# A change to a kernel

A Trainium2 kernel in raw Bass. Each change is traced through the code before it is run; then its result is given, and at the end why.

## The inputs

From the reference program:

~~~python
kernel_name = 'mk_vit_tower_d1_tok_img256_r4_03aa33'
~~~

The reference program's inputs, by name, type and shape:

~~~text
x: float32 [2, 64, 128, 64]
L0_tok_W: float32 [64, 1152]
L0_attn_W_in: float32 [64, 256]
L0_attn_conv_k: float32 [4, 128]
L0_attn_conv_b: float32 [128]
L0_attn_W_x: float32 [128, 144]
L0_attn_W_dt: float32 [16, 128]
L0_attn_b_dt: float32 [128]
L0_attn_A_log: float32 [128, 64]
L0_attn_D_param: float32 [128]
L0_attn_W_out: float32 [128, 64]
L0_ffn_route_id: int32 [64]
L0_ffn_Wi: float32 [128, 64]
L0_ffn_bi: float32 [128]
L0_ffn_Wr: float32 [2, 16, 128, 128]
L0_ffn_br: float32 [2, 16, 128]
L0_ffn_Ws: float32 [2, 1, 128, 128]
L0_ffn_bs: float32 [2, 1, 128]
L0_ffn_Wo: float32 [64, 128]
L0_ffn_bo: float32 [64]
~~~

## The kernel

This version passes the check below. Parts that the changes do not touch are left out, as marked.

~~~python
import concourse.bass as bass
from concourse import mybir
from contextlib import ExitStack
B, CH, T, V = 2, 64, 128, 64
PATCH, STRIDE = 16, 8
NP = T // STRIDE
L = V * NP
DM = 64
DI = 128
NS = 64
RK = 16
KC = 4
HID, NE, NL = 128, 16, 2
NG = 64
GT = B * L // NG
GB = NG // B
NF = PATCH // 2 + 1
RIF = 2 * NF
TL = 8
LR = L - TL
HL = L // 2
LN_EPS = 1e-5
E_EPS = 1e-12
ZERO_EXP = -110.0
C_ID, C_CC, C_IC, C_BD, C_DFT, C_IOTA, C_SHARED = 0, 128, 192, 320, 448, 512, 513
C_ALL = 514
def tower(nc, x, tok_w, w_in, conv_k, conv_b, w_x, w_dt, b_dt, a_log, d_par, w_out,
          route, wi, bi, wr, br, ws, bs, wo, bo, const, out):
    F32, I32, BF16 = mybir.dt.float32, mybir.dt.int32, mybir.dt.bfloat16
    ALU, ACT, AX = mybir.AluOpType, mybir.ActivationFunctionType, mybir.AxisListType
    ctx = ExitStack()
    with ctx:
        def sb(name, shape, dt=F32):
            return ctx.enter_context(nc.sbuf_tensor(name, shape, dt))
        def bc(ap, shape):
            return ap.broadcast_to(shape)
        def sem(name):
            return ctx.enter_context(nc.semaphore(name))
        cst = sb("cst", [128, C_ALL])
        xs = sb("xs", [128, B, NP, 4 * V])
        xlast = sb("xlast", [128, B, V])
# ... lines 42 to 44 left out
        wlast = sb("wlast", [128, 2 * DM])
# ... lines 46 to 56 left out
        A = sb("A", [128, NS])
# ... lines 58 to 70 left out
        wsh = sb("wsh", [HID, NL, HID])
        wrn = sb("wrn", [HID, NL, NE, HID])
        wexp = sb("wexp", [HID, NE, NL, HID])
# ... lines 74 to 83 left out
        warm = sb("warm", [128, 512], BF16)
# ... lines 85 to 98 left out
        def slot(b, k):
            return scr[:, b, k, :]
        ps = [[ctx.enter_context(nc.psum_tensor(f"ps{b}{p}", [128, L], F32)) for p in range(2)]
              for b in range(B)]
        def weff_to(h, odd):
            v = weff[64 * h:64 * h + 64, :, :, :].rearrange("p q a (k j e) -> p e (q a) k j", k=4, e=2)
            return v[:, odd]
        def weff_from(h, odd):
            v = ps[0][0][64 * odd:64 * odd + 64, 0:HL].rearrange("p (j k h r) -> p h r k j", k=4, h=2, r=8)
            return v[:, h]
        def at(b, c):
            return 2 * b + c + 1
        def back(b, c):
            return 2 * b + 2 - c
        def half(ap, c, n=L):
            return ap[:, HL * c:min(HL * c + HL, n)]
        names_load = ["s_const", "s_tokw", "s_attw", "s_convw", "s_wio", "s_bias", "s_ffnw", "s_route", "s_x00", "s_x01",
                      "s_x10", "s_x11", "s_ws", "s_wr0", "s_wr1", "s_wr2", "s_wr3"]
        ld = {n: sem(n) for n in names_load}
        s_weff_mm, s_weff, s_wlast = sem("s_weff_mm"), sem("s_weff"), sem("s_wlast")
        s_set, s_setx = sem("s_set"), sem("s_setx")
        s_wtr, s_wtrc = sem("s_wtr"), sem("s_wtrc")
        s_wd, s_wconv, s_onehot = sem("s_wd"), sem("s_wconv"), sem("s_onehot")
        s_prep = sem("s_prep")
        s_A, s_warm = sem("s_A"), sem("s_warm")
        s_tok, s_tokA, s_tokB = sem("s_tok"), sem("s_tokA"), sem("s_tokB")
        s_cc, s_sq, s_var, s_ln, s_rstd, s_xn = (sem(n) for n in
                                                 ["s_cc", "s_sq", "s_var", "s_ln", "s_rstd", "s_xn"])
        s_xc, s_res, s_u, s_gate = (sem(n) for n in ["s_xc", "s_res", "s_u", "s_gate"])
        s_dz, s_spl, s_dl, s_R, s_du, s_carry = (sem(n) for n in
                                                 ["s_dz", "s_spl", "s_dl", "s_R", "s_du", "s_carry"])
        s_safe, s_cnt, s_flag = sem("s_safe"), sem("s_cnt"), sem("s_flag")
        s_B0, s_C0, s_tl = sem("s_B0"), sem("s_C0"), sem("s_tl")
        s_w, s_E, s_rE, s_y0, s_argT, s_ET, s_rET, s_ysum, s_yg, s_tprod = (sem(n) for n in
            ["s_w", "s_E", "s_rE", "s_y0", "s_argT", "s_ET", "s_rET", "s_ysum", "s_yg", "s_tprod"])
        s_z2, s_h2, s_sq2, s_var2, s_ln2, s_rstd2, s_xn2 = (sem(n) for n in
            ["s_z2", "s_h2", "s_sq2", "s_var2", "s_ln2", "s_rstd2", "s_xn2"])
        s_wi, s_h1, s_l1, s_r1, s_l2, s_r2, s_resid, s_residc, s_fin, s_oc, s_out = (sem(n) for n in
            ["s_wi", "s_h1", "s_l1", "s_r1", "s_l2", "s_r2", "s_resid", "s_residc", "s_fin", "s_oc", "s_out"])
        s_t1, s_t1c, s_t2, s_t2c = (sem(n) for n in ["s_t1", "s_t1c", "s_t2", "s_t2c"])
        s_ex, s_exc4 = sem("s_ex"), sem("s_exc4")
        s_sel0 = sem("s_sel0")
        s_sel1 = [sem(f"s_sel1{b}") for b in range(B)]
        g_cp = [sem(f"g_cp{b}") for b in range(B)]
        g_E = [sem(f"g_E{b}") for b in range(B)]
        g_B = [sem(f"g_B{b}") for b in range(B)]
        g_w = [sem(f"g_w{b}") for b in range(B)]
        g_C = [sem(f"g_C{b}") for b in range(B)]
        g_L = [sem(f"g_L{b}") for b in range(B)]
        g_r = [sem(f"g_r{b}") for b in range(B)]
        g_v = [sem(f"g_v{b}") for b in range(B)]
        g_m = [sem(f"g_m{b}") for b in range(B)]
        g_y = [sem(f"g_y{b}") for b in range(B)]
        s_v, s_a, s_p = sem("s_v"), sem("s_a"), sem("s_p")
        ident = cst[:, C_ID:C_ID + 128]
        c_cc = cst[:, C_CC:C_CC + DM]
        c_bd = cst[:, C_BD:C_BD + 128]
# ... lines 156 to 158 left out
        def load_token_weights(queue, k):
            queue.dma_start(wt[RIF * k:RIF * k + RIF, :].rearrange("p (o c) -> p o c", c=CH),
                            tok_w[16 * k:16 * k + 16, :].rearrange("o (r c) -> r o c", r=RIF)).then_inc(ld["s_tokw"], 16)
        block = ctx.enter_context(nc.Block())
        @block.sync
        def _(sp):
            for k in range(2):
                load_token_weights(sp, k)
            for b in range(B):
                for k in range(2):
                    for h in range(b + 1):
                        sp.dma_start(xs[CH * h:CH * h + CH, b, 8 * k:8 * k + 8, :], x_v[b, h, :, 8 * k:8 * k + 8, :]
                                     ).then_inc(ld[f"s_x{b}{k}"], 16)
                for h in range(b + 1):
                    sp.dma_start(xlast[CH * h:CH * h + CH, b, :], x[b, :, T - 1, :]).then_inc(ld[f"s_x{b}1"], 16)
                if b == 0:
                    sp.dma_start(wsh[:, :, :], ws.rearrange("l s h d -> h (l s) d")).then_inc(ld["s_ws"], 16)
                    for k in range(2):
                        sp.dma_start(wi2[:, k, :], wi).then_inc(ld["s_wio"], 16)
                    sp.dma_start(won[:, :], wo).then_inc(ld["s_wio"], 16)
            for k in range(4):
                l, e = k // 2, NE // 2 * (k % 2)
                sp.dma_start(wrn[:, l, e:e + NE // 2, :], wr[l, e:e + NE // 2, :, :].rearrange("e h d -> h e d")
                             ).then_inc(ld[f"s_wr{k}"], 16)
            sp.wait_ge(s_exc4, 4)
            sp.wait_ge(ld["s_route"], 32)
            for b in range(B):
                with sp.Fori((2 * b + 1) * GB // 8, (2 * b + 2) * GB // 8) as i:
                    picked = [sp.value_load(rid[0:1, bass.ds(i * 4 + k, 1)], min_val=0, max_val=NE - 1) for k in range(4)]
                    for k in range(4):
                        sp.dma_start(wsel[:, bass.ds(i * 4 + k, 1), :, :], wexp[:, bass.ds(picked[k], 1), :, :]
                                     ).then_inc(s_sel1[b], 16)
            for b in range(B):
                for c in range(2):
                    sp.wait_ge(s_oc, at(b, c))
                    sp.dma_start(out[b, HL * c:HL * c + HL, :].rearrange("(p j) o -> p (j o)", j=4),
                                 half(slot(b, K0), c)[:, 0:4 * DM]).then_inc(s_out, 16)
            sp.wait_ge(s_out, 32 * B)
        @block.gpsimd
        def _(pool):
            def load(name, to, src):
                pool.dma_start(to, src).then_inc(ld[name], 16)
            for h in range(2):
                load("s_convw", w_in2[64 * h:64 * h + 64, :], w_in)
# ... lines 203 to 213 left out
            load("s_ffnw", bob[:, :], bo.rearrange("(p a) -> p a", a=1))
            pool.wait_ge(s_set, 1)
            for q in (0, 32, 64):
                load("s_bias", brest[q:q + NE, :, :], br.rearrange("l e h -> e l h"))
                load("s_bias", brest[q + NE:q + NE + 1, :, :], bs.rearrange("l s h -> s l h"))
            load("s_route", rid[:, :], route.rearrange("(a n) -> a n", a=1))
            load("s_route", ridb[:, :], route.rearrange("(a n) -> a n", a=1).broadcast_to([96, NG]))
            pool.memset(seg[:, :, :], 1.0).then_inc(s_p, 1)
            pool.wait_ge(s_p, 1)
            pool.memset(seg[:, :, 0:1], 0.0).then_inc(s_setx, 1)
            pool.memset(carry[:, :, :], 0.0).then_inc(s_setx, 1)
            steps = [1]
            def step(ins):
                ins.then_inc(s_p, 1)
                steps[0] += 1
                pool.wait_ge(s_p, steps[0])
            pool.wait_ge(ld["s_bias"], 96)
            step(pool.tensor_copy(bparts[:, :, :], brest[:, :, :]))
            for q, times in ((32, 1), (64, 2)):
                for _ in range(times):
                    step(pool.tensor_tensor(brest[q:q + 32], brest[q:q + 32], bparts[q:q + 32], ALU.subtract))
                    step(pool.tensor_copy(bparts[q:q + 32], brest[q:q + 32]))
            pool.wait_ge(s_exc4, 4)
            pool.wait_ge(ld["s_route"], 32)
            for b in range(B):
                pool.wait_ge(s_u, 2 * b + 2)
                pool.tensor_tensor(tprod[b].rearrange("p (t n) -> p t n", t=TL),
                                   bc(wx[:, RK:RK + 2 * NS].unsqueeze(1), [DI, TL, 2 * NS]),
                                   bc(u[b][:, LR:L].unsqueeze(2), [DI, TL, 2 * NS]), ALU.mult).then_inc(s_tprod, 1)
                with pool.Fori(2 * b * GB // 8, (2 * b + 1) * GB // 8) as i:
                    picked = [pool.value_load(rid[0:1, bass.ds(i * 4 + k, 1)], min_val=0, max_val=NE - 1) for k in range(4)]
                    for k in range(4):
                        pool.tensor_copy(wsel[:, bass.ds(i * 4 + k, 1), :, :], wexp[:, bass.ds(picked[k], 1), :, :]
                                         ).then_inc(s_sel0, 1)
        @block.scalar
        def _(act):
            act.dma_start(cst[:, :], const).then_inc(ld["s_const"], 16)
            for k in range(2, 4):
                load_token_weights(act, k)
            for k in range(2):
                act.dma_start(xs[CH:128, 0, 8 * k:8 * k + 8, :], x_v[0, 1, :, 8 * k:8 * k + 8, :]).then_inc(ld[f"s_x0{k}"], 16)
            act.dma_start(xlast[CH:128, 0, :], x[0, :, T - 1, :]).then_inc(ld["s_x01"], 16)
            steps = [0]
            def step(ins):
                ins.then_inc(s_a, 1)
                steps[0] += 1
                act.wait_ge(s_a, steps[0])
            def weights():
                act.wait_ge(s_weff_mm, 1)
                for h in range(2):
                    act.activation(weff_to(h, 0), weff_from(h, 0), ACT.Copy).then_inc(s_weff, 1)
            def decay_rates():
                act.wait_ge(ld["s_attw"], 96)
                step(act.activation(A[:, :], alog[:, :], ACT.Exp))
                act.activation(A[:, :], A[:, :], ACT.Copy, scale=-1.0).then_inc(s_A, 1)
            def tokens(b, c):
                to = tok[b][0:64, 1:].rearrange("p (v n) -> p n v", n=NP)
                act.wait_ge(s_tok, 3 * b + c + 1)
                act.activation(to[:, 8 * c:8 * c + 8, :], half(ps[b][0], c)[0:64, :].rearrange("p (n v) -> p n v", v=V),
                               ACT.Copy).then_inc(s_tokA, 1)
            def square(b, c):
                act.wait_ge(s_cc, at(b, c))
                act.activation(half(slot(b, K0), c), half(ps[b][1], c), ACT.Square).then_inc(s_sq, 1)
            def rstd(b, c):
                act.wait_ge(s_var, at(b, c))
                act.activation(half(slot(b, K1), c), half(ps[b][0], c), ACT.Ln, bias=ceps[:, 0:1]).then_inc(s_ln, 1)
                act.wait_ge(s_ln, at(b, c))
                act.activation(half(slot(b, K1), c), half(slot(b, K1), c), ACT.Exp, scale=-0.5).then_inc(s_rstd, 1)
            def swish(b):
                act.preload_act_table_set("silu_and_others")
                for c in range(2):
                    act.wait_ge(s_xc, at(b, c))
                    act.activation(half(u[b], c), half(ps[b][1], c), ACT.Silu, bias=cb[:, 0:1]).then_inc(s_u, 1)
                for c in range(2):
                    act.wait_ge(s_res, b + 1)
                    act.activation(half(gate[b], c), half(ps[b][0], c), ACT.Silu).then_inc(s_gate, 1)
                act.preload_act_table_set("natural_log_exp_and_others")
            def softplus(b, c):
                t = half(slot(b, K1), c)
                act.wait_ge(s_dz, back(b, c))
                step(act.activation(t, half(ps[b][1], c), ACT.Abs, bias=bdt[:, 0:1]))
                step(act.activation(t, t, ACT.Exp, scale=-1.0))
                act.activation(t, t, ACT.Ln, bias=1.0).then_inc(s_spl, 1)
            def decay(b, c):
                e, r = half(slot(b, K1), c, LR), half(rden[b], c, LR)
                act.wait_ge(s_R, back(b, c))
                act.activation(e, half(slot(b, K3), c, LR), ACT.Exp, scale=A[:, 0:1]).then_inc(s_E, 1)
                act.wait_ge(s_E, at(b, c))
                step(act.activation(r, e, ACT.Ln, bias=ceps[:, 1:2]))
                act.activation(r, r, ACT.Exp, scale=-1.0).then_inc(s_rE, 1)
            def tail_decay(b):
                e, r = xn[b][:, 0:NS * TL], rtail[b]
                act.wait_ge(s_argT, b + 1)
                act.activation(e, e, ACT.Exp).then_inc(s_ET, 1)
                act.wait_ge(s_ET, b + 1)
                step(act.activation(r, e, ACT.Ln, bias=ceps[:, 1:2]))
                act.activation(r, r, ACT.Exp, scale=-1.0).then_inc(s_rET, 1)
            def general(b):
                act.wait_ge(s_flag, b + 1)
                lanes = act.value_load(count[0:1, b:b + 1], min_val=0, max_val=128)
                with act.If(lanes < 128):
                    act.wait_ge(s_y0, 2 * b + 2)
                    with act.Fori(1, NS) as n:
                        act.wait_ge(g_y[b], n)
                        act.activation(wcur[:, 0:1], wx[:, bass.ds(n + RK, 1)], ACT.Copy).then_inc(g_cp[b], 1)
                        act.activation(wcur[:, 1:2], wx[:, bass.ds(n + RK + NS, 1)], ACT.Copy).then_inc(g_cp[b], 1)
                        act.activation(acur[:, 0:1], A[:, bass.ds(n, 1)], ACT.Copy).then_inc(g_cp[b], 1)
                        act.wait_ge(g_cp[b], n * 3)
                        act.activation(slot(b, K1)[:, 0:LR], slot(b, K3)[:, 0:LR], ACT.Exp, scale=acur[:, 0:1]
                                       ).then_inc(g_E[b], 1)
                        act.wait_ge(g_E[b], n)
                        act.activation(rden[b][:, :], slot(b, K1)[:, 0:LR], ACT.Ln, bias=ceps[:, 1:2]
                                       ).then_inc(g_L[b], 1)
                        act.wait_ge(g_L[b], n)
                        act.activation(rden[b][:, :], rden[b][:, :], ACT.Exp, scale=-1.0).then_inc(g_r[b], 1)
            def norm2(b, c):
                act.wait_ge(s_z2, at(b, c))
                act.activation(half(slot(b, K0), c)[64:128, :], half(ps[b][1], c)[64:128, :], ACT.Square).then_inc(s_sq2, 1)
                act.wait_ge(ld["s_ffnw"], 32)
                act.activation(half(h2[b], c)[0:DM, :], half(ps[b][1], c)[0:DM, :], ACT.Identity, bias=bob[:, 0:1]).then_inc(s_h2, 1)
            def rstd2(b, c):
                t = half(slot(b, K1), c)[64:128, :]
                act.wait_ge(s_var2, at(b, c))
                act.activation(t, half(ps[b][0], c)[64:128, :], ACT.Ln, bias=ceps[64:128, 0:1]).then_inc(s_ln2, 1)
                act.wait_ge(s_ln2, at(b, c))
                act.activation(t, t, ACT.Exp, scale=-0.5).then_inc(s_rstd2, 1)
            def relu_in(b, c):
                act.wait_ge(s_wi, at(b, c))
                act.activation(half(slot(b, K0), c), half(ps[b][1], c), ACT.Relu, bias=bib[:, 0:1]).then_inc(s_h1, 1)
            def relu(b, c, l):
                act.wait_ge(s_l1 if l == 0 else s_l2, at(b, c))
                act.activation(half(slot(b, K1), c), half(ps[b][0], c), ACT.Relu).then_inc(s_r1 if l == 0 else s_r2, 1)
            def residual_rows(b, c):
                act.wait_ge(s_resid, at(b, c))
                act.activation(half(slot(b, K0), c)[:, 0:4 * DM], half(ps[b][1], c)[:, 0:4 * DM], ACT.Copy
                               ).then_inc(s_residc, 1)
            act.preload_act_table_set("natural_log_exp_and_others")
            weights()
            tokens(0, 0)
            tokens(0, 1)
            act.wait_ge(s_set, 1)
            square(0, 0)
            square(0, 1)
            rstd(0, 0)
            rstd(0, 1)
            decay_rates()
            tokens(1, 0)
            act.wait_ge(ld["s_convw"], 80)
            swish(0)
            tokens(1, 1)
            softplus(0, 1)
            softplus(0, 0)
            decay(0, 0)
            decay(0, 1)
            tail_decay(0)
            square(1, 0)
            square(1, 1)
            rstd(1, 0)
            rstd(1, 1)
            general(0)
            swish(1)
            softplus(1, 1)
            softplus(1, 0)
            norm2(0, 0)
            norm2(0, 1)
            rstd2(0, 0)
            rstd2(0, 1)
            decay(1, 0)
            decay(1, 1)
            tail_decay(1)
            relu_in(0, 0)
            relu_in(0, 1)
            relu(0, 0, 0)
            relu(0, 1, 0)
            general(1)
# ... lines 389 to 403 left out
            residual_rows(1, 1)
        @block.tensor
        def _(pe):
            mm = nc.tensor.matmul
            def halves(pair, lhsT, rhs, n=L, start=True, stop=True):
                for c in range(0, n, 512):
                    last = mm(pair[:, c:min(c + 512, n)], lhsT, rhs[:, c:min(c + 512, n)], start=start, stop=stop)
                return last
            def token_weights():
                pe.wait_ge(ld["s_tokw"], 64)
                pe.wait_ge(ld["s_const"], 16)
                for j in range(DM // 8):
                    last = mm(ps[0][0][:, 64 * j:64 * j + 64], wt[:, 128 * j:128 * j + 128],
                              cst[0:4 * RIF, C_DFT:C_DFT + 4 * PATCH], start=True, stop=True)
                last.then_inc(s_weff_mm, 1)
            def tokens(b, k):
                if b == 0:
                    pe.wait_ge(s_weff, 4)
                pe.wait_ge(ld[f"s_x{b}{k}"], 32 + 32 * k)
                for q in range(4):
                    last = mm(half(ps[b][0], k), weff[:, q, :, :], xs[:, b, 8 * k:8 * k + 8, V * q:V * q + V],
                              start=q == 0, stop=q == 3)
                last.then_inc(s_tok, 1)
                if k == 1:
                    if b == 1:
                        pe.wait_ge(s_prep, 1)
                    pe.wait_ge(s_wlast, 1)
                    mm(ps[b][1][:, 0:V], wlast[:, :], xlast[:, b, :], start=True, stop=True).then_inc(s_tok, 1)
            def small_weights():
                pe.wait_ge(ld["s_attw"], 96)
                nc.tensor.transpose(ps[1][1][0:RK, 0:DI], wx[:, 0:RK], ident)
                pe.wait_ge(ld["s_wio"], 48)
                nc.tensor.transpose(ps[1][1][:, 128:128 + HID], wi2[:, :, :], ident)
                nc.tensor.transpose(ps[1][1][:, 256:256 + DM], won[:, :], cst[0:DM, C_ID:C_ID + DM])
                pe.wait_ge(ld["s_ws"], 16)
                for l in range(NL):
                    last = nc.tensor.transpose(ps[1][1][:, 512 + HID * l:512 + HID * l + HID], wsh[:, l, :], ident)
                last.then_inc(s_wtr, 1)
            def delta_weights():
                pe.wait_ge(s_wtrc, 1)
                mm(ps[1][1][:, 384:384 + DI], wxT[:, :], wdt[:, :], start=True, stop=True).then_inc(s_wd, 1)
            def centered(b, c):
                pe.wait_ge(s_tokA, 2 * b + 2)
                pe.wait_ge(s_tokB, 3 * b + 3)
                if b == 1:
                    pe.wait_ge(s_exc4, 4)
                for late in range(2):
                    last = mm(half(ps[b][1], c)[64 * late:64 * late + 64, :], c_cc,
                              tok[b][:, HL * c + 1 - late:HL * c + HL + 1 - late], start=True, stop=True)
                last.then_inc(s_cc, 1)
            def variance(b, c):
                pe.wait_ge(s_sq, at(b, c))
                mm(half(ps[b][0], c), c_bd, half(slot(b, K0), c), start=True, stop=True).then_inc(s_var, 1)
            def conv(b, c):
                pe.wait_ge(s_wconv, 1)
                pe.wait_ge(s_xn, at(b, c))
                to = HL * c
                mm(half(ps[b][1], c), w_conv[:, 1, :], xn[b][:, to + 2:to + 2 + HL], start=True, stop=False)
                mm(half(ps[b][1], c), w_conv[:, 0, :], xn[b][:, to:to + HL], start=False, stop=True).then_inc(s_xc, 1)
            def residual(b):
                pe.wait_ge(s_xn, 2 * b + 2)
                for c in range(2):
                    rows, first = slice(64 * (1 - c), 64 * (1 - c) + 64), HL * c + 3 - c
                    last = mm(half(ps[b][0], c), w_in2[rows, DI:2 * DI], xn[b][rows, first:first + HL],
                              start=True, stop=True)
                last.then_inc(s_res, 1)
            def delta(b, c):
                pe.wait_ge(s_prep, 1)
                pe.wait_ge(s_u, 2 * b + 2)
                mm(half(ps[b][1], c), wdelta[:, :], half(u[b], c), start=True, stop=True).then_inc(s_dz, 1)
            def first_state(b):
                for c in range(2):
                    pe.wait_ge(s_gate, at(b, c))
                    mm(half(ps[b][0], c, LR), bc(wx[:, RK:RK + 1], [DI, 128]), half(u[b], c, LR),
                       start=True, stop=True).then_inc(s_B0, 1)
            def first_state_c(b):
                pe.wait_ge(s_dl, 2 * b + 2)
                pe.wait_ge(s_flag, b + 1)
                for c in range(2):
                    mm(half(ps[b][1], c, LR), bc(wx[:, RK + NS:RK + NS + 1], [DI, 128]), half(u[b], c, LR),
                       start=True, stop=True).then_inc(s_C0, 1)
            def safe_lanes(b):
                pe.wait_ge(s_safe, b + 1)
                mm(ps[b][1][0:1, LR + 4:LR + 5], safe[:, b:b + 1], onecol[:, :], start=True, stop=True).then_inc(s_cnt, 1)
            def tail(b):
                pe.wait_ge(s_w, 2 * b + 2)
                pe.wait_ge(s_tprod, b + 1)
                for c in range(2):
                    last = mm(half(ps[b][0], c), ones, half(tprod[b], c), start=True, stop=True)
                last.then_inc(s_tl, 1)
            def general(b):
                pe.wait_ge(s_flag, b + 1)
                lanes = pe.value_load(count[0:1, b:b + 1], min_val=0, max_val=128)
                with pe.If(lanes < 128):
                    pe.wait_ge(s_y0, 2 * b + 2)
                    with pe.Fori(1, NS) as n:
                        pe.wait_ge(g_cp[b], n * 3)
                        pe.wait_ge(g_y[b], n)
                        halves(ps[b][1], bc(wcur[:, 0:1], [DI, 128]), u[b], LR).then_inc(g_B[b], 1)
                        pe.wait_ge(g_w[b], n)
                        halves(ps[b][1], bc(wcur[:, 1:2], [DI, 128]), u[b], LR).then_inc(g_C[b], 1)
            def attention_out(b, c):
                pe.wait_ge(s_ysum, b + 1)
                mm(half(ps[b][1], c), c_ic, tok[b][:, HL * c + 1:HL * c + 1 + HL], start=True, stop=False)
                pe.wait_ge(s_yg, at(b, c))
                mm(half(ps[b][1], c), wout[:, :, :], half(slot(b, K1), c), start=False, stop=True).then_inc(s_z2, 1)
            def variance2(b, c):
                pe.wait_ge(s_sq2, at(b, c))
                mm(half(ps[b][0], c)[64:128, :], c_bd[64:128, 64:128], half(slot(b, K0), c)[64:128, :],
                   start=True, stop=True).then_inc(s_var2, 1)
            def ffn_in(b, c):
                pe.wait_ge(s_h2, at(b, c))
                pe.wait_ge(s_xn2, at(b, c))
                mm(half(ps[b][1], c), wiT[64:128, :], half(slot(b, K2), c)[64:128, :], start=True, stop=True
                   ).then_inc(s_wi, 1)
            def ffn_layer(b, c, l):
# ... lines 520 to 531 left out
                per, g0 = 128 // GT, (2 * b + c) * GB // 2
                to = half(ps[b][0], c)
                for i in range(4):
                    mm(to[:, 128 * i:128 * i + 128], onehott[:, g0 + per * i:g0 + per * i + per, :], bparts[:, l, :],
                       start=i == 0, stop=False, skip_group_check=True)
                for i in range(4):
                    for k in range(per):
                        t = 128 * i + GT * k
                        last = mm(to[GT * k:GT * k + GT, 128 * i:128 * i + 128], h[:, t:t + GT],
                                  wsel[:, g0 + per * i + k, l, :], start=False, stop=True, skip_group_check=True)
                last.then_inc(s_l1 if l == 0 else s_l2, 1)
            def ffn_turn(b, c, l):
                pe.wait_ge(s_r1 if l == 0 else s_r2, at(b, c))
                for i in range(4):
                    cols = slice(HL * c + 128 * i, HL * c + 128 * i + 128)
                    last = nc.tensor.transpose(ps[b][1][:, cols], slot(b, K1)[:, cols], ident)
                last.then_inc(s_t1 if l == 0 else s_t2, 1)
            def ffn_out(b, c):
                hv = half(slot(b, K3), c).rearrange("p (t j) -> p j t", j=4)
                rv = half(h2[b], c).rearrange("p (t j) -> p j t", j=4)
                to = half(ps[b][0], c)
                pe.wait_ge(s_t2c, at(b, c))
                for j in range(4):
                    last = nc.tensor.transpose(half(ps[b][1], c)[:, DM * j:DM * j + DM], rv[:, j, :], cst[0:DM, C_ID:C_ID + DM])
                last.then_inc(s_resid, 1)
                for j in range(4):
                    last = mm(to[:, DM * j:DM * j + DM], hv[:, j, :], woT[:, :], start=True, stop=True)
                last.then_inc(s_fin, 1)
            def experts(k):
                l, e = k // 2, NE // 2 * (k % 2)
                pe.wait_ge(ld[f"s_wr{k}"], 16)
                if k == 0:
                    pe.wait_ge(s_tokA, 4)
                    pe.wait_ge(s_tokB, 6)
                if k >= 2:
                    pe.wait_ge(s_exc4, k - 1)
                for i in range(NE // 2):
                    last = nc.tensor.transpose(ps[1][1 - k % 2][:, 128 * i:128 * i + 128], wrn[:, l, e + i, :], ident)
                last.then_inc(s_ex, 1)
            pe.wait_ge(s_warm, 1)
            for _ in range(16):
                mm(ps[1][0][:, 0:512], warm[:, 0:128], warm[:, :], start=True, stop=True)
            token_weights()
            tokens(0, 0)
            tokens(0, 1)
            centered(0, 0)
            centered(0, 1)
            small_weights()
            variance(0, 0)
            variance(0, 1)
            tokens(1, 0)
            delta_weights()
            conv(0, 0)
            conv(0, 1)
            residual(0)
            delta(0, 1)
            delta(0, 0)
            tokens(1, 1)
            first_state(0)
            experts(0)
            experts(1)
            experts(2)
            experts(3)
            safe_lanes(0)
            first_state_c(0)
            centered(1, 0)
            centered(1, 1)
            variance(1, 0)
            variance(1, 1)
            tail(0)
            general(0)
            conv(1, 0)
            conv(1, 1)
            residual(1)
            delta(1, 1)
            delta(1, 0)
            attention_out(0, 0)
            attention_out(0, 1)
            variance2(0, 0)
            variance2(0, 1)
            first_state(1)
            safe_lanes(1)
            first_state_c(1)
            ffn_in(0, 0)
            ffn_in(0, 1)
# ... lines 617 to 645 left out
        def _(dve):
            v = nc.vector
            steps = [0]
            def step(ins):
                ins.then_inc(s_v, 1)
                steps[0] += 1
                dve.wait_ge(s_v, steps[0])
            def constants():
                v.memset(warm[:, :], 0.0).then_inc(s_warm, 1)
                v.memset(onecol[:, :], 1.0)
                v.memset(ceps[:, 0:1], LN_EPS)
                for b in range(B):
                    v.memset(xn[b][:, 0:2], 0.0)
                    v.memset(tok[b][:, 0:1], 0.0)
                v.memset(brest[:, :, :], 0.0)
                v.memset(ceps[:, 1:2], E_EPS).then_inc(s_set, 1)
            def token_weights():
                dve.wait_ge(s_weff_mm, 1)
                for h in range(2):
                    v.tensor_copy(weff_to(h, 1), weff_from(h, 1)).then_inc(s_weff, 1)
                dve.wait_ge(s_weff, 4)
                v.reduce_sum(wlast[:, :], weff[:, :, :, :].rearrange("p q a o -> p (a o) q"), AX.X).then_inc(s_wlast, 1)
            def conv_weights():
                dve.wait_ge(ld["s_convw"], 80)
                v.tensor_tensor(w_conv[:, :, :], bc(w_in2[:, 0:DI].unsqueeze(1), [128, 2, DI]), taps[:, :, :], ALU.mult
                                ).then_inc(s_wconv, 1)
            def small_weights():
                dve.wait_ge(s_wtr, 1)
                v.tensor_copy(wxT[:, :], ps[1][1][0:RK, 0:DI])
                v.tensor_copy(wiT[:, :], ps[1][1][:, 128:128 + HID])
                v.tensor_copy(woT[:, :], ps[1][1][:, 256:256 + DM]).then_inc(s_wtrc, 1)
                v.tensor_tensor(wsh[:, :, :], ps[1][1][:, 512:512 + NL * HID].rearrange("p (l h) -> p l h", h=HID),
                                bc(ident.unsqueeze(1), [HID, NL, HID]), ALU.add)
                v.tensor_scalar(nbdt[:, :], bdt[:, :], -1.0, None, ALU.mult)
                step(v.reduce_sum(wmean[:, :], wout[:, 0, :], AX.X))
                step(v.tensor_scalar(wmean[:, :], wmean[:, :], 1.0 / DM, None, ALU.mult))
                v.tensor_scalar(wout[:, 1, :], wout[:, 0, :], wmean[:, 0:1], None, ALU.subtract)
                dve.wait_ge(s_A, 1)
                v.reduce_max(amax[:, :], A[:, 1:NS], AX.X)
            def routes():
                dve.wait_ge(ld["s_route"], 32)
                step(v.tensor_scalar(onehot[:, :], ridb[:, :], cst[0:96, C_IOTA:C_IOTA + 1],
                                     cst[0:96, C_SHARED:C_SHARED + 1], ALU.is_equal, ALU.add))
                v.tensor_copy(onehott[:, :, :], bc(onehot[:, :].unsqueeze(2), [96, NG, GT])).then_inc(s_onehot, 1)
            def delta_weights():
                dve.wait_ge(s_wd, 1)
                v.tensor_copy(wdelta[:, :], ps[1][1][:, 384:384 + DI]).then_inc(s_prep, 1)
            def tokens(b):
                to = tok[b][64:128, 1:].rearrange("p (v n) -> p n v", n=NP)
                dve.wait_ge(s_tok, 3 * b + 1)
                v.tensor_copy(to[:, 0:7, :], ps[b][0][64:128, V:HL].rearrange("p (n v) -> p n v", v=V)).then_inc(s_tokB, 1)
                dve.wait_ge(s_tok, 3 * b + 2)
                v.tensor_copy(to[:, 7:15, :], ps[b][0][64:128, HL:L].rearrange("p (n v) -> p n v", v=V)).then_inc(s_tokB, 1)
                dve.wait_ge(s_tok, 3 * b + 3)
                v.tensor_copy(to[:, NP - 1, :], ps[b][1][64:128, 0:V]).then_inc(s_tokB, 1)
            def experts(k):
                l, e = k // 2, NE // 2 * (k % 2)
                dve.wait_ge(s_ex, k + 1)
                v.tensor_tensor(wexp[:, e:e + NE // 2, l, :], ps[1][1 - k % 2][:, :].rearrange("p (e h) -> p e h", h=HID),
                                bc(wsh[:, l:l + 1, :], [HID, NE // 2, HID]), ALU.add).then_inc(s_exc4, 1)
            def norm(b, c):
                dve.wait_ge(s_rstd, at(b, c))
                v.tensor_tensor(xn[b][:, HL * c + 2:HL * c + HL + 2], half(ps[b][1], c), half(slot(b, K1), c), ALU.mult
                                ).then_inc(s_xn, 1)
            def steps_sum(b):
                R, d = slot(b, K3), slot(b, K0)
                v.memset(R[:, L - 1:L], 0.0)
                for c in (1, 0):
                    dve.wait_ge(s_spl, back(b, c))
                    v.scalar_tensor_tensor(half(d, c), half(ps[b][1], c), nbdt[:, 0:1], half(slot(b, K1), c),
                                           ALU.max, ALU.add).then_inc(s_dl, 1)
                    dve.wait_ge(s_dl, back(b, c))
                    if c == 1:
                        v.tensor_tensor_scan(R[:, HL:L - 1][:, ::-1], d[:, HL + 1:L][:, ::-1],
                                             bc(bdt[:, 0:1], [128, HL - 1]), 0.0, ALU.add, ALU.add).then_inc(s_R, 1)
                    else:
                        v.tensor_tensor_scan(R[:, 0:HL][:, ::-1], d[:, 1:HL + 1][:, ::-1],
                                             bc(bdt[:, 0:1], [128, HL]), R[:, HL:HL + 1], ALU.add, ALU.add
                                             ).then_inc(s_R, 1)
                    v.scalar_tensor_tensor(half(slot(b, K2), c), half(d, c), bdt[:, 0:1], half(u[b], c), ALU.add, ALU.mult
                                           ).then_inc(s_du, 1)
                    dve.wait_ge(s_R, back(b, c))
                    if c == 1:
                        step(v.tensor_scalar(safe[:, b:b + 1], amax[:, 0:1], R[:, LR - 1:LR], None, ALU.mult))
                        v.tensor_scalar(safe[:, b:b + 1], safe[:, b:b + 1], ZERO_EXP, None, ALU.is_le).then_inc(s_safe, 1)
                        v.tensor_tensor(xn[b][:, 0:NS * TL].rearrange("p (n t) -> p n t", t=TL),
                                        bc(R[:, LR:L].unsqueeze(1), [128, NS, TL]),
                                        bc(A[:, :].unsqueeze(2), [128, NS, TL]), ALU.mult).then_inc(s_argT, 1)
            def counted(b):
                dve.wait_ge(s_cnt, b + 1)
                v.tensor_copy(count[0:1, b:b + 1], ps[b][1][0:1, LR + 4:LR + 5]).then_inc(s_flag, 1)
                dve.wait_ge(s_flag, b + 1)
                return dve.value_load(count[0:1, b:b + 1], min_val=0, max_val=128)
            def first_state(b):
                w = slot(b, K0)
                dve.wait_ge(s_du, 2 * b + 2)
                for c in range(2):
                    dve.wait_ge(s_B0, at(b, c))
                    v.tensor_tensor(half(w, c, LR), half(ps[b][0], c, LR), half(slot(b, K2), c, LR), ALU.mult).then_inc(s_w, 1)
                for c in range(2):
                    wc = half(w, c, LR)
                    dve.wait_ge(s_w, at(b, c))
                    dve.wait_ge(s_E, at(b, c))
                    step(v.tensor_tensor(wc, wc, half(slot(b, K1), c, LR), ALU.mult))
                    step(v.tensor_tensor_scan(wc, bc(onecol[:, 0:1], [128, wc.shape[1]]), wc,
                                              0.0 if c == 0 else w[:, HL - 1:HL], ALU.mult, ALU.add))
                dve.wait_ge(s_setx, 2)
                v.tensor_copy(carry[:, b, 0:1], w[:, LR - 1:LR]).then_inc(s_carry, 1)
                dve.wait_ge(s_carry, b + 1)
                for c in range(2):
                    wc = half(w, c, LR)
                    dve.wait_ge(s_rE, at(b, c))
                    step(v.tensor_tensor(wc, wc, half(rden[b], c, LR), ALU.mult))
                    dve.wait_ge(s_C0, at(b, c))
                    v.tensor_tensor(wc, wc, half(ps[b][1], c, LR), ALU.mult).then_inc(s_y0, 1)
                dve.wait_ge(s_y0, 2 * b + 2)
            def general(b, lanes):
                y, E = slot(b, K0)[:, 0:LR], slot(b, K1)[:, 0:LR]
                with dve.If(lanes < 128):
                    v.memset(gbuf[:, 0:1], 0.0).then_inc(g_y[b], 1)
                    dve.wait_ge(g_y[b], 1)
                    with dve.Fori(1, NS) as n:
                        dve.wait_ge(g_B[b], n)
                        v.tensor_tensor(gbuf, ps[b][1][:, 0:LR], slot(b, K2)[:, 0:LR], ALU.mult
                                        ).then_inc(g_w[b], 1)
                        dve.wait_ge(g_w[b], n)
                        dve.wait_ge(g_E[b], n)
                        v.tensor_tensor(gbuf, gbuf, E, ALU.mult).then_inc(g_v[b], 1)
                        dve.wait_ge(g_v[b], n * 4 - 3)
                        v.tensor_tensor_scan(gbuf, bc(onecol[:, 0:1], [128, LR]), gbuf, 0.0,
                                             ALU.mult, ALU.add).then_inc(g_v[b], 1)
                        dve.wait_ge(g_v[b], n * 4 - 2)
                        v.tensor_copy(carry[:, b, bass.ds(n, 1)], gbuf[:, LR - 1:LR]).then_inc(g_v[b], 1)
                        dve.wait_ge(g_v[b], n * 4 - 1)
                        dve.wait_ge(g_r[b], n)
                        v.tensor_tensor(gbuf, gbuf, rden[b][:, :], ALU.mult).then_inc(g_v[b], 1)
                        dve.wait_ge(g_v[b], n * 4)
                        dve.wait_ge(g_C[b], n)
                        v.tensor_tensor(gbuf, gbuf, ps[b][1][:, 0:LR], ALU.mult).then_inc(g_m[b], 1)
                        dve.wait_ge(g_m[b], n)
                        v.tensor_tensor(y, y, gbuf, ALU.add).then_inc(g_y[b], 1)
                        dve.wait_ge(g_y[b], n + 1)
            def tail(b):
                E = xn[b][:, 0:NS * TL]
                w = xn[b][:, NS * TL:2 * NS * TL]
                w3 = w.rearrange("p (n t) -> p n t", t=TL)
                bt = ps[b][0][:, :].rearrange("p (t c n) -> p c n t", c=2, n=NS)
                dve.wait_ge(s_tl, b + 1)
                step(v.tensor_tensor(w3, bt[:, 0], bc(slot(b, K2)[:, LR:L].unsqueeze(1), [128, NS, TL]), ALU.mult))
                dve.wait_ge(s_ET, b + 1)
                step(v.tensor_tensor(w, w, E, ALU.mult))
                step(v.tensor_tensor(w3[:, :, 0], w3[:, :, 0], carry[:, b, :], ALU.add))
                step(v.tensor_tensor_scan(w, seg[:, :, :].rearrange("p n t -> p (n t)"), w, 0.0, ALU.mult, ALU.add))
                dve.wait_ge(s_rET, b + 1)
                step(v.tensor_tensor(w, w, rtail[b], ALU.mult))
                step(v.tensor_tensor(w3, w3, bt[:, 1], ALU.mult))
                step(v.reduce_sum(ytail[:, b, :], w3.rearrange("p n t -> p t n"), AX.X))
            def gated(b, c):
                y, uc = half(slot(b, K0), c), half(u[b], c)
                if c == 0:
                    v.scalar_tensor_tensor(y, uc, dpar[:, 0:1], y, ALU.mult, ALU.add).then_inc(s_ysum, 1)
                    dve.wait_ge(s_ysum, b + 1)
                else:
                    n = LR - HL
                    v.scalar_tensor_tensor(y[:, 0:n], uc[:, 0:n], dpar[:, 0:1], y[:, 0:n], ALU.mult, ALU.add)
                    step(v.scalar_tensor_tensor(y[:, n:HL], uc[:, n:HL], dpar[:, 0:1], ytail[:, b, :], ALU.mult, ALU.add))
                v.tensor_tensor(half(slot(b, K1), c), y, half(gate[b], c), ALU.mult).then_inc(s_yg, 1)
            def ffn_copy(b, c, l):
                dve.wait_ge(s_t1 if l == 0 else s_t2, at(b, c))
                v.tensor_copy(half(slot(b, K2 if l == 0 else K3), c), half(ps[b][1], c)
                              ).then_inc(s_t1c if l == 0 else s_t2c, 1)
            def norm2(b, c):
                dve.wait_ge(s_rstd2, at(b, c))
                v.tensor_tensor(half(slot(b, K2), c)[64:128, :], half(ps[b][1], c)[64:128, :],
                                half(slot(b, K1), c)[64:128, :], ALU.mult).then_inc(s_xn2, 1)
            def out_add(b, c):
                dve.wait_ge(s_fin, at(b, c))
                dve.wait_ge(s_residc, at(b, c))
                rows = half(slot(b, K0), c)[:, 0:4 * DM]
                v.tensor_tensor(rows, rows, half(ps[b][0], c)[:, 0:4 * DM], ALU.add).then_inc(s_oc, 1)
            constants()
            token_weights()
            tokens(0)
            conv_weights()
            small_weights()
            delta_weights()
            norm(0, 0)
            norm(0, 1)
            routes()
            tokens(1)
            steps_sum(0)
            experts(0)
            experts(1)
            lanes = counted(0)
            experts(2)
            experts(3)
            first_state(0)
            general(0, lanes)
            norm(1, 0)
            norm(1, 1)
            gated(0, 0)
            tail(0)
            gated(0, 1)
            steps_sum(1)
            norm2(0, 0)
            norm2(0, 1)
            lanes = counted(1)
            first_state(1)
            general(1, lanes)
            gated(1, 0)
            ffn_copy(0, 0, 0)
            ffn_copy(0, 1, 0)
            tail(1)
            gated(1, 1)
            ffn_copy(0, 0, 1)
# ... lines 861 to 871 left out
_INS = ["x", "L0_tok_W", "L0_attn_W_in", "L0_attn_conv_k", "L0_attn_conv_b", "L0_attn_W_x", "L0_attn_W_dt",
        "L0_attn_b_dt", "L0_attn_A_log", "L0_attn_D_param", "L0_attn_W_out", "L0_ffn_route_id", "L0_ffn_Wi",
        "L0_ffn_bi", "L0_ffn_Wr", "L0_ffn_br", "L0_ffn_Ws", "L0_ffn_bs", "L0_ffn_Wo", "L0_ffn_bo"]
def shape_constants():
# ... lines 876 to 879 left out
    c[:, C_CC:C_CC + DM] = np.tile(eye - mean, (2, 1))
    c[:, C_BD:C_BD + 128] = np.kron(np.eye(2), mean)
    c[:, C_IC:C_IC + 128] = np.tile(np.hstack([eye, eye - mean]), (2, 1))
# ... lines 883 to 891 left out
def kernel(**inputs):
# ... lines 893 to 897 left out
    for name in _INS:
        a = np.ascontiguousarray(inputs[name])
        arrays[f"in_{name}"] = a
        args.append(nc.dram_tensor(f"in_{name}", a.shape, mybir.dt.from_np(a.dtype), kind="ExternalInput").ap())
    c = shape_constants()
    arrays["shape_constants"] = c
    args.append(nc.dram_tensor("shape_constants", c.shape, mybir.dt.float32, kind="ExternalInput").ap())
    args.append(nc.dram_tensor("out_tokens", (B, L, DM), mybir.dt.float32, kind="ExternalOutput").ap())
# ... lines 906 to 909 left out
~~~

## The check

Each version is built for the chip and then run in the instruction-level simulator with its race detector on. The run must end, and the outputs must be finite and agree with the reference within bounds. A version can fail by a data race, a semaphore race, a deadlock, NaN or inf, wrong values, a read of memory that it has not written, or a refusal by the build. The simulator fills memory that was never written with NaN and refuses most reads of bytes that still belong to an earlier tile. The race detector takes semaphore waits and drains, with what follows from them, as order. Queue order serves between TensorE's matmuls and transposes, except in the row-tile case below; on another engine it does not order a compute instruction's write after an earlier compute instruction's read, whatever the distance. It also counts as data races, when nothing orders them, two engines on one PSUM bank and 32-partition quadrant, reads included; two matmuls from different row tiles of one tiling mode into one bank and quadrant; and two Pool instructions in which different Q7 cores both read or both write the same 16 partitions, the cores being counted from each operand's start partition. A wait on an engine's compute instruction covers its earlier compute instructions. Most reads of SBUF or PSUM bytes last written under another tensor's name are refused, padding included.

## Change 1, to the kernel above

~~~diff
--- before.py
+++ after.py
@@ -136,7 +136,7 @@
         s_wi, s_h1, s_l1, s_r1, s_l2, s_r2, s_resid, s_residc, s_fin, s_oc, s_out = (sem(n) for n in
             ["s_wi", "s_h1", "s_l1", "s_r1", "s_l2", "s_r2", "s_resid", "s_residc", "s_fin", "s_oc", "s_out"])
         s_t1, s_t1c, s_t2, s_t2c = (sem(n) for n in ["s_t1", "s_t1c", "s_t2", "s_t2c"])
-        s_ex, s_exc4 = sem("s_ex"), sem("s_exc4")
+        s_ex, s_exc = sem("s_ex"), sem("s_exc")
         s_sel0 = sem("s_sel0")
         s_sel1 = [sem(f"s_sel1{b}") for b in range(B)]
         g_cp = [sem(f"g_cp{b}") for b in range(B)]
@@ -180,7 +180,7 @@
                 l, e = k // 2, NE // 2 * (k % 2)
                 sp.dma_start(wrn[:, l, e:e + NE // 2, :], wr[l, e:e + NE // 2, :, :].rearrange("e h d -> h e d")
                              ).then_inc(ld[f"s_wr{k}"], 16)
-            sp.wait_ge(s_exc4, 4)
+            sp.wait_ge(s_exc, 8)
             sp.wait_ge(ld["s_route"], 32)
             for b in range(B):
                 with sp.Fori((2 * b + 1) * GB // 8, (2 * b + 2) * GB // 8) as i:
@@ -233,7 +233,7 @@
                 for _ in range(times):
                     step(pool.tensor_tensor(brest[q:q + 32], brest[q:q + 32], bparts[q:q + 32], ALU.subtract))
                     step(pool.tensor_copy(bparts[q:q + 32], brest[q:q + 32]))
-            pool.wait_ge(s_exc4, 4)
+            pool.wait_ge(s_exc, 8)
             pool.wait_ge(ld["s_route"], 32)
             for b in range(B):
                 pool.wait_ge(s_u, 2 * b + 2)
@@ -360,16 +360,16 @@
             tokens(1, 0)
             act.wait_ge(ld["s_convw"], 80)
             swish(0)
-            tokens(1, 1)
             softplus(0, 1)
             softplus(0, 0)
-            decay(0, 0)
-            decay(0, 1)
-            tail_decay(0)
+            tokens(1, 1)
             square(1, 0)
             square(1, 1)
             rstd(1, 0)
             rstd(1, 1)
+            decay(0, 0)
+            decay(0, 1)
+            tail_decay(0)
             general(0)
             swish(1)
             softplus(1, 1)
@@ -424,11 +424,11 @@
                     last = mm(half(ps[b][0], k), weff[:, q, :, :], xs[:, b, 8 * k:8 * k + 8, V * q:V * q + V],
                               start=q == 0, stop=q == 3)
                 last.then_inc(s_tok, 1)
-                if k == 1:
-                    if b == 1:
-                        pe.wait_ge(s_prep, 1)
-                    pe.wait_ge(s_wlast, 1)
-                    mm(ps[b][1][:, 0:V], wlast[:, :], xlast[:, b, :], start=True, stop=True).then_inc(s_tok, 1)
+            def tokens_last(b):
+                if b == 1:
+                    pe.wait_ge(s_exc, 8)
+                pe.wait_ge(s_wlast, 1)
+                mm(ps[b][1][:, 0:V], wlast[:, :], xlast[:, b, :], start=True, stop=True).then_inc(s_tok, 1)
             def small_weights():
                 pe.wait_ge(ld["s_attw"], 96)
                 nc.tensor.transpose(ps[1][1][0:RK, 0:DI], wx[:, 0:RK], ident)
@@ -445,8 +445,6 @@
             def centered(b, c):
                 pe.wait_ge(s_tokA, 2 * b + 2)
                 pe.wait_ge(s_tokB, 3 * b + 3)
-                if b == 1:
-                    pe.wait_ge(s_exc4, 4)
                 for late in range(2):
                     last = mm(half(ps[b][1], c)[64 * late:64 * late + 64, :], c_cc,
                               tok[b][:, HL * c + 1 - late:HL * c + HL + 1 - late], start=True, stop=True)
@@ -558,22 +556,24 @@
                     last = mm(to[:, DM * j:DM * j + DM], hv[:, j, :], woT[:, :], start=True, stop=True)
                 last.then_inc(s_fin, 1)
             def experts(k):
-                l, e = k // 2, NE // 2 * (k % 2)
-                pe.wait_ge(ld[f"s_wr{k}"], 16)
-                if k == 0:
-                    pe.wait_ge(s_tokA, 4)
-                    pe.wait_ge(s_tokB, 6)
+                l, e = k // 4, 4 * (k % 4)
+                pe.wait_ge(ld[f"s_wr{k // 2}"], 16)
+                pe.wait_ge(s_prep, 1)
                 if k >= 2:
-                    pe.wait_ge(s_exc4, k - 1)
-                for i in range(NE // 2):
-                    last = nc.tensor.transpose(ps[1][1 - k % 2][:, 128 * i:128 * i + 128], wrn[:, l, e + i, :], ident)
+                    pe.wait_ge(s_exc, k - 1)
+                for i in range(4):
+                    last = nc.tensor.transpose(half(ps[1][1], k % 2)[:, 128 * i:128 * i + 128], wrn[:, l, e + i, :], ident)
                 last.then_inc(s_ex, 1)
+            def keep_warm(n, bank):
+                for _ in range(n):
+                    mm(bank, warm[:, 0:128], warm[:, :], start=True, stop=True)
             pe.wait_ge(s_warm, 1)
-            for _ in range(16):
-                mm(ps[1][0][:, 0:512], warm[:, 0:128], warm[:, :], start=True, stop=True)
+            keep_warm(16, ps[1][0][:, 0:HL])
             token_weights()
+            keep_warm(5, ps[1][0][:, 0:HL])
             tokens(0, 0)
             tokens(0, 1)
+            tokens_last(0)
             centered(0, 0)
             centered(0, 1)
             small_weights()
@@ -583,15 +583,20 @@
             delta_weights()
             conv(0, 0)
             conv(0, 1)
+            experts(0)
+            experts(1)
             residual(0)
+            experts(2)
             delta(0, 1)
             delta(0, 0)
+            experts(3)
+            experts(4)
+            experts(5)
+            experts(6)
+            experts(7)
             tokens(1, 1)
+            tokens_last(1)
             first_state(0)
-            experts(0)
-            experts(1)
-            experts(2)
-            experts(3)
             safe_lanes(0)
             first_state_c(0)
             centered(1, 0)
@@ -690,19 +695,17 @@
             def delta_weights():
                 dve.wait_ge(s_wd, 1)
                 v.tensor_copy(wdelta[:, :], ps[1][1][:, 384:384 + DI]).then_inc(s_prep, 1)
-            def tokens(b):
+            def tokens(b, k):
                 to = tok[b][64:128, 1:].rearrange("p (v n) -> p n v", n=NP)
-                dve.wait_ge(s_tok, 3 * b + 1)
-                v.tensor_copy(to[:, 0:7, :], ps[b][0][64:128, V:HL].rearrange("p (n v) -> p n v", v=V)).then_inc(s_tokB, 1)
-                dve.wait_ge(s_tok, 3 * b + 2)
-                v.tensor_copy(to[:, 7:15, :], ps[b][0][64:128, HL:L].rearrange("p (n v) -> p n v", v=V)).then_inc(s_tokB, 1)
-                dve.wait_ge(s_tok, 3 * b + 3)
-                v.tensor_copy(to[:, NP - 1, :], ps[b][1][64:128, 0:V]).then_inc(s_tokB, 1)
+                first, src = ((0, ps[b][0][64:128, V:HL]), (7, ps[b][0][64:128, HL:L]), (15, ps[b][1][64:128, 0:V]))[k]
+                src = src.rearrange("p (n v) -> p n v", v=V)
+                dve.wait_ge(s_tok, 3 * b + k + 1)
+                v.tensor_copy(to[:, first:first + src.shape[1], :], src).then_inc(s_tokB, 1)
             def experts(k):
-                l, e = k // 2, NE // 2 * (k % 2)
+                l, e = k // 4, 4 * (k % 4)
                 dve.wait_ge(s_ex, k + 1)
-                v.tensor_tensor(wexp[:, e:e + NE // 2, l, :], ps[1][1 - k % 2][:, :].rearrange("p (e h) -> p e h", h=HID),
-                                bc(wsh[:, l:l + 1, :], [HID, NE // 2, HID]), ALU.add).then_inc(s_exc4, 1)
+                v.tensor_tensor(wexp[:, e:e + 4, l, :], half(ps[1][1], k % 2).rearrange("p (e h) -> p e h", h=HID),
+                                bc(wsh[:, l:l + 1, :], [HID, 4, HID]), ALU.add).then_inc(s_exc, 1)
             def norm(b, c):
                 dve.wait_ge(s_rstd, at(b, c))
                 v.tensor_tensor(xn[b][:, HL * c + 2:HL * c + HL + 2], half(ps[b][1], c), half(slot(b, K1), c), ALU.mult
@@ -825,24 +828,32 @@
                 v.tensor_tensor(rows, rows, half(ps[b][0], c)[:, 0:4 * DM], ALU.add).then_inc(s_oc, 1)
             constants()
             token_weights()
-            tokens(0)
+            tokens(0, 0)
+            tokens(0, 1)
+            tokens(0, 2)
             conv_weights()
             small_weights()
             delta_weights()
             norm(0, 0)
             norm(0, 1)
+            tokens(1, 0)
             routes()
-            tokens(1)
-            steps_sum(0)
             experts(0)
             experts(1)
-            lanes = counted(0)
             experts(2)
             experts(3)
+            experts(4)
+            experts(5)
+            experts(6)
+            experts(7)
+            tokens(1, 1)
+            tokens(1, 2)
+            steps_sum(0)
+            norm(1, 0)
+            norm(1, 1)
+            lanes = counted(0)
             first_state(0)
             general(0, lanes)
-            norm(1, 0)
-            norm(1, 1)
             gated(0, 0)
             tail(0)
             gated(0, 1)
~~~

### Trace

1. Hunks in order.
- Semaphores: `s_exc4` becomes `s_exc`.
- SP and Pool: both `wait_ge(s_exc4, 4)` become `wait_ge(s_exc, 8)`; they guard reads of `wexp`.
- ACT order: after `swish(0)` come `softplus(0, 1)`, `softplus(0, 0)`, `tokens(1, 1)`, `square(1, *)`, `rstd(1, *)`, then `decay(0, *)`, `tail_decay(0)`, `general(0)`.
- PE `tokens`: the last-patch matmul moves to `tokens_last(b)`, with `s_exc` 8 in place of `s_prep` 1 for b = 1.
- PE `centered`: loses its `s_exc4` wait.
- PE `experts`: eight rounds of four transposes, into halves of `ps[1][1]`; `keep_warm` is new, on `ps[1][0]`.
- PE order: `experts` spread between `conv(0, 1)` and `tokens(1, 1)`; `tokens_last(1)` follows.
- DVE `tokens(b, k)` split in three; `experts` in eight.
- DVE order: `tokens(1, 0)`, `routes`, eight `experts`, `tokens(1, 1)`, `tokens(1, 2)`, `steps_sum(0)`, `norm(1, 0)`, `norm(1, 1)`, `counted(0)`, `first_state(0)`, `general(0, lanes)`.

2. Semaphore rename and count. Each DVE `experts(k)` increments `s_exc` once, for k = 0..7, so 8 is reached exactly at the end. SP and Pool wait for 8, which covers every write of `wexp`. The printed code keeps no user of `s_exc4`.

3. Do the eight rounds cover the experts? `l, e = k // 4, 4 * (k % 4)`: k = 0 gives l 0, e 0..3; k = 3 gives l 0, e 12..15; k = 7 gives l 1, e 12..15. The load wait is `s_wr{k // 2}`: k = 1 waits s_wr0 (l 0, experts 0..7), k = 3 waits s_wr1 (8..15), k = 7 waits s_wr3. All of `wrn` that is read has been loaded.

4. Is `ps[1][1]` free for round 0? `small_weights` and `delta_weights` used columns 0..767. DVE reads them in `small_weights` and then in `delta_weights`, whose copy increments `s_prep`. PE's `pe.wait_ge(s_prep, 1)` covers that copy and DVE's earlier instructions, the `wsh` add from bank 1 among them. Rounds 0 and 1 fill banks 0 and 1. Round 2 returns to bank 0 with `wait_ge(s_exc, 1)`, so DVE's round 0 is finished. Round 7 waits for 6, which is DVE's round 5 on bank 1. No PE write meets a DVE read in one bank.

5. `tokens_last(1)` writes `ps[1][1]` columns 0..63 after `s_exc` 8, so after the last read by `experts`. `centered(1, c)` comes later on PE and waits for `s_tokB` 6, DVE's read of those columns. The wait removed from `centered` is covered.

6. `keep_warm(5, ps[1][0][:, 0:HL])` writes a bank whose only later writer is PE itself in `tokens(1, 0)`, with `start=True`. No engine reads that bank before `s_tok` 4. PE queue order serves between the matmuls.

7. DVE `tokens(b, k)`: k = 0 has a source of 448 columns, 7 rows, into `to[:, 0:7]`; k = 1 has 512, 8 rows, into 7:15; k = 2 has 64, one row, into 15:16. The waits are 3b + 1, 3b + 2, 3b + 3. PE increments `s_tok` in the order (0,0), (0,1), last(0), (1,0), (1,1), last(1), giving 1..6. The counts agree. ACT reads partitions 0..63 and DVE 64..127 of each bank, which are different quadrants.

8. Do the engines reach the expert rounds? PE `conv(0, 0)` waits for `s_xn` 1, from DVE `norm(0, 0)`, after DVE `delta_weights` (`s_wd`, already issued by PE) and `small_weights` (`s_A`, from ACT `decay_rates`, after `rstd(0, 1)`, whose variance PE has issued). DVE `tokens(1, 0)` needs `s_tok` 4, issued by PE before `conv`. So DVE reaches `experts(0)`. PE `experts(2)` waits for `s_exc` 1, which arrives. `delta(0, *)` needs `s_u` 2 from ACT `swish(0)`, whose inputs `conv` supplies. The `s_gate` half needs `residual(0)`, issued. All proceed.

9. Next stretch. PE finishes `experts(7)`, `tokens(1, 1)`, `tokens_last(1)`. ACT runs both `softplus` on `s_dz`, then `tokens(1, 1)` on `s_tok` 5. DVE does `tokens(1, 1)` and `tokens(1, 2)`, then `steps_sum(0)`: `s_spl` 1 and 2 are present, so `s_dl` reaches 2, `s_safe` 1, `s_R` 2. PE does `first_state(0)` on `s_gate` 2, then `safe_lanes(0)` on `s_safe` 1, which increments `s_cnt`.

10. The order after that is the question: does the early `norm(1, 0)` on DVE depend on something behind `counted(0)`? DVE now stands at `dve.wait_ge(s_rstd, at(b, c))`, with `at(1, 0)` = 2 + 0 + 1 = 3. `rstd(0, 0)` and `rstd(0, 1)` gave `s_rstd` 2. The third comes from ACT `rstd(1, 0)`, which follows `square(1, 0)`, which waits for `s_cc` 3. That is the increment of PE `centered(1, 0)`.

11. Where is PE? The order is `first_state(0)`, `safe_lanes(0)`, `first_state_c(0)`, `centered(1, 0)`; the diff keeps it. `first_state_c(0)` has `pe.wait_ge(s_dl, 2 * b + 2)`, met at 2, then `pe.wait_ge(s_flag, b + 1)`, needing 1. `s_flag` is incremented only by the `tensor_copy` in DVE `counted`, whose first call, `counted(0)`, now comes after `norm(1, 0)` and `norm(1, 1)`. Before the change `counted(0)` came ahead of both norms.

12. The cycle: DVE `norm(1, 0)` waits for `s_rstd` 3; ACT `square(1, 0)` waits for `s_cc` 3; PE `first_state_c(0)`, ahead of `centered(1, 0)` in PE's stream, waits for `s_flag` 1; `counted(0)` sits behind `norm(1, 0)` on DVE. A wait stops its engine's own stream, and the Trainium skill's architecture page says each engine has its own instruction stream and program counter, synchronized only through semaphores, so none of the three can pass. Could another increment open it? SP waits for `s_oc` after its loops; Pool, after batch 0, waits for `s_u` 4, from `swish(1)`, behind ACT's stall. Neither touches `s_flag`, `s_cc` or `s_rstd`.

13. Could something fail before the stall? The moved accesses before it are ordered by steps 2 to 9. `safe_lanes(0)` writes bank 1 of `ps[0][1]` after `s_safe`, which follows DVE's read of that half; DVE's c = 0 read is in bank 0. The left-out part of `ffn_layer` comes later than the stall and decides nothing.

14. Weighing: data paths and counts of the expert rework close, and no race shows ahead of the stall. The DVE, ACT and PE cycle holds on every schedule and for every input, since it depends on no runtime value. The forecast is a run that stops with those engines waiting on one another.

Verdict before the run: it deadlocks (chance of passing: 3 in 100).

### Result

The version deadlocked.

~~~text
DeadlockException: Deadlock detected!
simulate(): machine quiescent with 29 timeline(s) still parked — deadlock:
  core 0 I-1063: parked on SemWait { wait: SyncWait { sync_type: semaphore, id: 151, ant_name: Some("s_flag"), wait_mode: sem_ge_imm, wait_value: Some(1), wait_reg: None }, receive_overhead_ns: 29 }
  core 0 I-1553: parked on SemWait { wait: SyncWait { sync_type: semaphore, id: 137, ant_name: Some("s_rstd"), wait_mode: sem_ge_imm, wait_value: Some(3), wait_reg: None }, receive_overhead_ns: 7 }
  core 0 I-312: parked on SemWait { wait: SyncWait { sync_type: semaphore, id: 181, ant_name: Some("s_oc"), wait_mode: sem_ge_imm, wait_value: Some(1), wait_reg: None }, receive_overhead_ns: 0 }
  core 0 I-487: parked on SemWait { wait: SyncWait { sync_type: semaphore, id: 141, ant_name: Some("s_u"), wait_mode: sem_ge_imm, wait_value: Some(4), wait_reg: None }, receive_overhead_ns: 35 }
  core 0 I-668: parked on SemWait { wait: SyncWait { sync_type: semaphore, id: 133, ant_name: Some("s_cc"), wait_mode: sem_ge_imm, wait_value: Some(3), wait_reg: None }, receive_overhead_ns: 8 }
[cut]
~~~

## Trying a fix

Steps 10 to 12 found this: I-1063 parks on `s_flag` 1, I-1553 on `s_rstd` 3, I-668 on `s_cc` 3; the message is cut. A repair must issue `counted(0)` before `norm(1, 0)`; moving that one line keeps both norms ahead of `first_state(0)`.

~~~diff
--- before.py
+++ after.py
@@ -850,7 +850,7 @@
             tokens(1, 2)
             steps_sum(0)
+            lanes = counted(0)
             norm(1, 0)
             norm(1, 1)
-            lanes = counted(0)
             first_state(0)
             general(0, lanes)
~~~

`counted(0)` needs only `s_cnt` 1, which `safe_lanes(0)` supplies, so `s_flag` releases `first_state_c(0)`, then `centered(1, 0)`, `square(1, 0)`, `rstd(1, 0)` and both norms. `lanes` stays live across the norms, as it did across `experts(2)` before the change. The remaining risk is a second fault past the old stall: the norms now precede `general(0)`, and the storage behind `gbuf` and `rden` is left out. An overlap with `xn[1]` seems unlikely. Chance of passing: 87 in 100.

The patched version passed the check.

The run confirms that the patched version ends with correct values; it was not run on a chip. The patch cures the cycle and keeps the early norms, which now stand behind the wait for `s_cnt` 1. "must issue `counted(0)` before `norm(1, 0)`" is too strong: `first_state_c(0)` alone could go behind `variance(1, 1)` on PE, untested. The storage behind `gbuf` is not printed, and the result does not say whether `general(0)` entered its branch.

## Why change 1 failed

The deciding rule comes from the code and the Trainium skill's architecture page: each engine has its own instruction stream, engines synchronize only through semaphores, and a wait holds back its own stream. Before the change, `lanes = counted(0)` stood ahead of both norms on DVE, so the flag never depended on them. A chip would hang as well, since every increment that could end one of the three waits stands behind another of them; not run.

The trace in hindsight. The forecast was right, and steps 10 to 12 decided it. Step 6 is too narrow where it calls `tokens(1, 0)` the bank's only later writer: `variance(1, 0)`, `residual(1)` and `first_state(1)` write `ps[1][0]` later as well. They too are matmuls of PE, and the first printed readers are the `tokens(1, 0)` of ACT and DVE at `s_tok` 4, so the step's point stands. The closing of steps 2 to 9 is supported by the pass of the patched version, which keeps the expert rework, the counts and the split of `tokens`. Step 13 set aside the left-out part of `ffn_layer`, which lies behind the stall.

To carry over. When a block that waits is moved ahead of another on one engine's queue, follow its semaphore back through the other queues and check that no wait there needs an increment that the move has put behind the block.
